# A change to a kernel

A Trainium2 kernel in raw Bass. Each change is traced through the code before it is run; then its result is given, and at the end why.

## The inputs

The reference program's inputs, by name, type and shape:

~~~text
x: float32 [16, 128, 256]
ctx_2048: float32 [16, 128, 256]
mask_BxS2_if1: int32 [16, 128]
L0_attn_W_to_kv: float32 [64, 256]
L0_attn_W_compress: float32 [32, 64]
L0_attn_ln_gamma: float32 [32]
L0_attn_ln_beta: float32 [32]
L0_attn_W_q_comp: float32 [32, 32]
L0_attn_W_kv_comp: float32 [64, 32]
L0_attn_W_comp2lat: float32 [64, 32]
L0_attn_W_out_res: float32 [256, 64]
L0_attn_b_out_res: float32 [256]
L0_xattn_w_q: float32 [256, 256]
L0_xattn_w_k: float32 [64, 256]
L0_xattn_w_v: float32 [64, 256]
L0_xattn_w_o: float32 [256, 256]
L0_xattn_b_o: float32 [256]
L0_ffn_gate_weight: float32 [32, 256]
L0_ffn_gate_up_proj: float32 [32, 192, 256]
L0_ffn_down_proj: float32 [32, 256, 96]
~~~

## The kernel

This version passes the check below. Parts that the changes do not touch are left out, as marked.

~~~python
import itertools
import concourse.bass as bass
from concourse import mybir
from contextlib import ExitStack
NB, P, D = 16, 128, 256
KC = D // P
NE, NI, TOP = 32, 96, 8
SENT = 7
NG, HG, HD = 8, 4, 8
GD = NG * HD
DL, DC = 64, 32
QR = GD // 2
CR = 3 * QR
KR = CR + 1
MR = KR + NG
BIG = 1e30
EPS = 1e-5
KEEP = 0.8
H = 64
VW = 66
VP = P + 16
NTOK = NB * P
SLOTS = NTOK // P
NFULL = NTOK * SENT // P
# ... lines 25 to 31 stand in the diff
NLATE = NBLK - NA
DUMMY = NE * (SLOTS + 1)
REG = SLOTS + 1
ROW = D + NE + TOP + 1
PITCH = 304
NRING = 5
# ... lines 38 to 44 stand in the diff
C1 = 3 * P + 4 * DC + NG
C2 = P + NE + NE + NFULL + SLOTS + NE + 4 + TOP + NB + 1
PERIOD = 18.74
AT = {
    "PE": {"r4": -3.9, "r6": 0.5, "r7": 3.5, "kv": 5.8, "r8": 6.8, "r9": 7.9, "r11": 9.9, "r12": 11.9, "kT": 11.0, "r13": 15.3,
           "wqs": 16, "r15": 18.5, "r16": 20.4, "r17": 23.7, "r17b": 25.7, "mx0": 27.1, "mx1": 27.7, "mx2": 28.4, "mx3": 29.2, "mx4": 30.1, "mx5": 31,
           "c": 32.9, "sm": 34.4, "s0": 34.5, "s1": 35.6, "s2": 36.1, "s3": 36.6, "s4": 36.8, "s5": 37.6, "pv0": 38.9, "pv1": 40.2,
           "vt": 43.5, "oT": 46.6, "wo": 50.8, "xT": 56.9, "lg": 58.0, "rk": 62.9, "la1": 74.5 + (SEEN - 1) * PERIOD,
           "la2": 80 + (SEEN - 1) * PERIOD, "la3": 86.2 + (SEEN - 1) * PERIOD},
    "ACT": {"mk": -7, "r7": 5.7, "kv": 6.3, "r8": 7.3, "r10": 8.2, "r11": 9.3, "r12": 12, "kT": 11.5, "r15": 18.9, "r16": 21.4,
           "r17": 24.6, "r17b": 26.4, "c": 33.8, "s0": 34.9, "s1": 36.4, "s2": 37, "s3": 37.6, "s4": 38.1, "s5": 39.4, "pv1": 41.8,
           "oT": 46.9, "xT": 57.8, "g1": 60.1},
    "DVE": {"r1": -17.3, "mi": -9.85, "r4": -3.1, "r5": -1.5, "r6": 1.1, "r7": 4.8, "mk": 6, "kv": 7.6, "r9": 8.6, "r10": 14.1, "r13": 16.1,
           "wqc": 17, "r16": 22.2, "mx0": 27.9, "mx1": 28.6, "mx2": 29.3, "mx3": 30.2, "mx4": 31, "mx5": 31.5,
            "vt": 43.5, "wo": 51.8, "n3": 55.7, "g1": 58.7, "g2": 60.6, "g3": 61.3, "g4": 61.5, "g5": 61.8, "g6": 62.1,
           "po": 62.9, "g7": 64, "g8": 73.7, "g9": 74.2, "g10": 75.2, "g11": 75.4, "g12": 75.6, "g13": 75.8, "la1": 77.4 + (SEEN - 1) * PERIOD,
           "la2": 83 + (SEEN - 1) * PERIOD, "la3": 86.5 + (SEEN - 1) * PERIOD},
    "POOL": {"r1": -12, "r4": -2.2, "r7": 3.9, "r13": 17.4, "kL": 29.5, "r17": 46.3, "wo": 51.5, "xT": 60, "sc0": 74.6, "sc1": 77.4, "sc2": 80.5,
           "sc3": 82.6, "sc4": 84.5, "sc5": 86.4, "sc6": 87.7},
    "SP": {"ldx": -6.0, "ldc": -2.0, "n3": 42.5, **{f"w{n}": 25.0 + 12.0 * n for n in range(10)}}}
ONCE = {"mi", "mk", "wqs", "wqc", "la1", "la2", "la3"} | {f"w{n}" for n in range(10)}
PAIR0, PAIR = 47.1, 3.2
SOON = {"g7": (0, -1.2, 0), **{f"g{n}": (-6, -10.6, -12.5) for n in range(8, 14)}, **{f"sc{k}": (-5, -9.26 + 1.1 * k - (0, 2.8, 5.9, 8, 9.9, 11.8, 13.1)[k], -11 + 1.1 * k - (0, 2.8, 5.9, 8, 9.9, 11.8, 13.1)[k]) for k in range(SENT)}}
END = {
    "PE": {"oT": 46.9, "wo": 50.1, "xT": 53.3, "lg": 56.5, "rk": 59.7},
    "ACT": {"oT": 47.3, "xT": 53.6, "g1": 57},
    "DVE": {"wo": 50.6, "n3": 52.2, "g1": 56.9, "g2": 57.9, "g3": 58, "g4": 58.1, "g5": 58.2, "po": 60.3, "g6": 61, "g7": 61.1},
    "POOL": {"r17": 28.5, "wo": 51.3}}
PAIRS = {
    "PE": {"T0": 41.5, "T1": 41.6, "G0": 45.2, **{f"P{q}": PAIR0 + PAIR * q for q in range(EARLY)}, "cn": 59.8, "pk": 63},
    "ACT": {"xt0": 42, "xt1": 42.1, "th0": 46.6, **{f"P{q}": PAIR0 + 0.4 + PAIR * q for q in range(EARLY)}},
    "DVE": {**{f"me{q}": PAIR0 - 2.7 + PAIR * q for q in range(EARLY + 1)}, "me0": 44.2, **{f"ab{q}": PAIR0 - 0.3 + PAIR * q for q in range(EARLY + 1)}, "ab0": 47,
            "cn": 60.5, "pl": 63.8},
    "POOL": {"st0": 56, "st1": 57.5, "st2": 59, "st3": 60.5, "st4": 65.2},
    "SP": {}}
def when(engine, step, at, b):
    if b == NB - 1 and step in END.get(engine, {}):
        at = END[engine][step]
    elif b >= SEEN and step in SOON:
        at += SOON[step][b - SEEN]
    return at + PERIOD * b
ORDER = {e: [(s, b) for _, s, b in sorted([(when(e, s, at, b), s, b) for s, at in steps.items() for b in range(NB) if s not in ONCE or b == 0]
                                          + [(at + PERIOD * (NB - 1), s, 0) for s, at in PAIRS[e].items()])] for e, steps in AT.items()}
ENDING = [(s, NB - 1) for s in ("oT", "wo", "xT", "lg", "rk")]
# ... lines 89 to 94 left out
def decoder_kernel(nc, x, xT, ctxT, maskT, wgu, wd, gateT, wtokv, wcompT, woutresT, wc2l, wqkv, gb, bout, bo,
# ... lines 96 to 98 left out
    with ExitStack() as ctx:
# ... lines 100 to 141 left out
        x2 = sb("x2", [P, NB, D])
        ctx_all = sb("ctx_all", [P, 2 * D])
        ctx_sb = [ctx_all[:, p * D:(p + 1) * D].rearrange("p (k n) -> p k n", k=KC) for p in range(2)]
        mcol = sb("mcol", [P, NB], i32)
        padcol = sb("padcol", [P, NB])
# ... lines 147 to 163 left out
        KA = [KA_all[:, p * NG * P:(p + 1) * NG * P].rearrange("p (g m) -> p g m", g=NG) for p in range(2)]
        va, vaL = two("va", [P, 2 * VP]), two("vaL", [P, 2 * VP])
        va_g = [v[:, :].rearrange("p (n w) -> p n w", n=2)[:, :, 0:P].rearrange("p n (k c) -> p n k c", c=32) for v in va]
        vaL_g = [v[:, :].rearrange("p (n w) -> p n w", n=2)[:, :, 0:P].rearrange("p n (i k c) -> p n i k c", k=2, c=32) for v in vaL]
        NM = sb("NM", [P, 4, 32])
        PT = sb("PT", [P, NG, HG, P])
        KL = sb("KL", [P, NG * H], f32r)
        VC = sb("VC", [P, 2, HG, P])
        rdx = two("rdx", [P, NG * HG])
        rowb = two("rowb", [P, PITCH])
        nlmax = [one(), one()]
        ev, mr1, mr2 = two("ev", [P, NE + TOP]), sb("mr1", [P, NE + TOP]), sb("mr2", [P, NE + TOP])
        e8, e7, kept, out8, e8k = (sb(n, [P, TOP]) for n in ("e8", "e7", "kept", "out8", "e8k"))
        tot, rtot, ksum, rk = (one() for _ in range(4))
        cum = [sb(f"cum{n}", [P, 2 * TOP]) for n in range(4)]
        M16, Msum = two("M16", [P, NE], bf16), two("Msum", [P, NE], bf16)
        ce0, pt = sb("ce0", [P, NE]), sb("pt", [P, NE])
        idx = two("idx", [P, TOP], i32)
        stack, seen4 = sb("stack", [P, 5 * NE], bf16), sb("seen4", [P, 4 * NE], bf16)
        cc, jnk = sb("cc", [P, 3]), con[:, P:P + 5 * SLOTS].rearrange("p (n s) -> p n s", n=5)
        ge, oh = con[:, P + 5 * SLOTS:P + 5 * SLOTS + NLATE], sb("oh", [P, NLATE])
        begun, old, whole, low, nmine, excl, incl, v2, vr, taken = (one() for _ in range(10))
        NPICK = 2 * NLATE
        pick, pickp = sb("pick", [P, NPICK]), sb("pickp", [P, NE])
        found = pool_a[:, 8 * PITCH:8 * PITCH + NPICK]
        tbl_i = sb("tbl_i", [P, PADS_AT + NE], i32)
        tbl_f, mine = sb("tbl_f", [P, NBLK]), sb("mine", [P, NBLK])
        pad = sb("pad", [P, PITCH])
        xblk = [u.rearrange("p (j d) -> p j d", j=2) for u in [pool_a[:, n * 2 * PITCH:(n + 1) * 2 * PITCH] for n in range(4)]
                + [u[:, :, :, :].rearrange("p a t c -> p (a t c)")[:, 0:2 * PITCH].bitcast(f32) for u in qN]]
        flat, room = PT[:, :, :, :].rearrange("p s h n -> p (s h n)"), iter(range(0, 4096, 2 * NI))
        def shared(n):
            return [flat[:, at:at + n] for at in (next(room) for _ in range(2))]
        dst_all = sb("dst_all", [P, 2 * NDST], i32)
        kjnk, ksl, dst = con[:, 3 * P - 4 * TOP:3 * P].rearrange("p (n k) -> p n k", n=4), two("ksl", [P, 2]), [dst_all[:, 2 * n:2 * n + 2] for n in range(NDST)]
        wjnk, wsl = con[:, 3 * P:3 * P + 4 * NE].rearrange("p (a e) -> p a e", a=4), two("wsl", [P, 2])
        th, av, hv = ([u.rearrange("p (j n) -> p j n", j=2) for u in shared(2 * NI)] for _ in range(3))
        xTb = [flat[:, at:at + 2 * D].rearrange("p (j d) -> p j d", j=2) for at in (1536, 2048)]
        yb = [flat[:, at:at + 2 * D].rearrange("p (j d) -> p j d", j=2) for at in (2560, 3072, 3584)] + [wq_sb[:, :, :], ctx_all[:, :].rearrange("p (j d) -> p j d", j=2), sb("yb5", [P, 2, D])[:, :, :]]
        hTb = [VC[0:NI, n, 0:2, :] for n in range(2)]
        spent = wgu_sb[:, :, :, :].rearrange("p k e n -> p (k e n)")
        NFIN = 5
        fin = [pool_a[:, 18 * D - SENT * D:]] + [u[:, 0:SENT * D].bitcast(f32) for u in (KA_all, Q2_all)] + [spent[:, n * SENT * D:(n + 1) * SENT * D] for n in range(2)]
# ... lines 207 to 213 stand in the diff
        END_PS = bank[7][:, :]
        def ring_bank(use, b):
            if (use, b) in ENDING:
                return END_PS
            return RING[TURN[use, b] % NRING]
        PER = dict(Q2=2, Q3c=2, qT=2, mx=6, rmax=6, s=6, e=6, pv=2, cu=4, gu=2, keep=2, mr1=2, e8=2, fsum=4)
        names = ("wsum w_tok w_first w_kv w_small w_more wgu wd setup_v setup_g setup_p folded zw "
                 "cen mv1 xeps c mvc rsc chat chatT chT qkv rc rsn qk v_sb qkT qkT_sb "
                 "ss smax p rden pT pT_sb oT oT_sb o1 x1 mv2 rs2 x1b x1nT x1nT_sb q qh ql qT Q2 "
                 "kv klo va vl kl kT KA pc tokrow pad padded "
                 "mx rmax cT Q3c s e pv vc vt rdx on oT2 oT2_sb wo x2 ve mv3 rs3 x2n "
                 "xT xT_sb lg nlmax eall e8 mr1 M16 rtot cu keep e8k mr2 ce0 rk ce rnk pt p8 idx ms "
                 "tab snap grp cums pick lists "
                 "XT xtc gu th av bv hT hts Y yc w k dst fsum fadd").split()
        S = {n: ctx.enter_context(nc.semaphore("s_" + n)) for n in names}
        def several(name, n):
            S[name] = [ctx.enter_context(nc.semaphore(f"s_{name}{k}")) for k in range(n)]
        for name, n in (("rest", 2), ("x_in", 2), ("xT_in", 2), ("ctx_in", 2), ("sc", 2), ("bl", FEED), ("pr", FEED), ("fin", NFIN), ("out", 4)):
            several(name, n)
        def nth(name, b, k=1):
            return b * PER.get(name, 1) + k
        def landed(b, n=1):
            return 16 * n * (b // 2 + 1)
        def stored(eng, q):
            eng.wait_ge(S["pr"][q % FEED], 32 * (q // FEED) + 16 * BLOCKS[q])
        block = ctx.enter_context(nc.Block())
        def schedule(engine, steps):
            for step, b in ORDER[engine]:
                steps[step](b)
        @block.sync
        def _(sp):
            def small(name, *loads):
                for dst, src in loads:
                    sp.dma_start(dst, src).then_inc(S[name], 16)
            def ldx_both(b):
                sp.dma_start(xin[b % 2][:, :], x[b]).then_inc(S["x_in"][b % 2], 16)
                sp.dma_start(xinT[b % 2].rearrange("p (k n) -> p k n", k=KC), xT[b]).then_inc(S["xT_in"][b % 2], 16)
            def ldx(b):
                if b >= 2:
                    sp.wait_ge(S["x1"], nth("x1", b - 2))
                if b != 1:
                    ldx_both(b)
                if b == 0:
# ... lines 257 to 291 left out
            sp.wait_ge(S["x1b"], NB)
            sp.wait_ge(S["x1nT"], NB)
            kept = []
            four, blk = [sp.alloc_register(f"four{n}") for n in range(4)], {}
            def load_four(at, most):
                sp.load(four, tbl_i[0:1, at:at + 4])
                return [sp.snap(r, min_val=0, max_val=most) for r in four]
            for q in range(NPAIR):
                if 2 * q == NA:
                    sp.wait_ge(S["lists"], 4)
                    sp.wait_ge(S["padded"], 16 * (NE + 1))
                    for p in range(2):
                        sp.wait_ge(S["sc"][p], 16 * SENT * NB // 2)
                if q % 2 == 0:
                    blk = load_four(ROWS_AT + 2 * q, NE * REG * P)
                if q == 4:
                    sp.wait_ge(S["qT"], nth("qT", NB - 1, 2))
# ... lines 309 to 319 left out
                if q - 11 in FETCH:
                    store(FETCH[q - 11])
                    kept.append(FETCH[q - 11])
            for b in range(NB):
                if b not in kept:
                    store(b)
            for n in range(4):
                sp.wait_ge(S["out"][n], 16 * NB // 4)
        @block.gpsimd
        def _(pool):
# ... lines 330 to 357 left out
            gp.memset(stack[:, 0:NE], 0.0).then_inc(S["setup_g"], 1)
# ... lines 359 to 362 left out
            gp.memset(Msum[1][:, :], 0.0).then_inc(S["setup_g"], 1)
# ... lines 364 to 394 left out
            def xT(b):
# ... lines 396 to 399 left out
                if b == 0:
                    gp.tensor_copy(pad[:, ROW - 1:ROW], tok8[:, NB:NB + 1]).then_inc(S["pad"], 1)
# ... lines 402 to 423 left out
        def _(act):
# ... lines 425 to 431 left out
            def mk(_):
                act.wait_ge(S["w_first"], 16)
                for p in range(2):
                    copy(Q2[p][CR:KR, :, :, :, :].rearrange("p f a h n -> p (f a h n)"), own8[CR:KR, 0:1].to_broadcast([1, 2 * HG * P]))
# ... lines 436 to 459 left out
            def r16(b):
                act.wait_ge(S["q"], nth("q", b))
                act.wait_ge(S["rs2"], nth("rs2", b))
                ac.activation(qN[b % 2][:, :, 0:2, :], R_PS[b % 2][:, 0:D].rearrange("p (a c) -> p a c", c=QR).unsqueeze(2).to_broadcast([P, HG * 2, 2, QR]),
# ... lines 464 to 471 left out
            def kv(b):
                o = ring_bank("kv", b)
                act.wait_ge(S["kv"], nth("kv", b))
                copy(kN3[b % 2][:, :, 0:3:2, :], o[:, 0:GD].rearrange("p (f c) -> p f c", f=2).unsqueeze(2).to_broadcast([P, 2, 2, QR]))
# ... lines 476 to 495 left out
            def c(b):
                act.wait_ge(S["cT"], nth("cT", b))
                for half in (1, 0):
                    for pair in range(2):
                        at = 32 * (2 * half + pair)
                        last = copy(Q2[b % 2][CR:MR, :, half, 2 * pair:2 * pair + 2, :].rearrange("p f h n -> p f (h n)"),
                                    ring_bank("c", b)[at:at + 1 + NG, 0:P].unsqueeze(1).to_broadcast([1 + NG, 2, P]))
# ... lines 503 to 505 left out
                    act.wait_ge(S["s"], nth("s", b, i + 1))
                    if b > 0 and i % 3 == 0:
                        act.wait_ge(S["pv"], nth("pv", b - 1, i // 3 + 1))
                    ac.activation(PT[:, i, :, :].rearrange("p h n -> p (h n)"), ring_bank(f"s{i}", b)[:, :], ACT.Exp,
                                  scale=float(HD) ** -0.5).then_inc(S["e"], 1)
                return f
            def pv(b):
                act.wait_ge(S["pv"], nth("pv", b, 2))
                if b >= 2:
                    act.wait_ge(S["vt"], nth("vt", b - 2))
                copy(VC[:, b % 2, :, :].rearrange("p h n -> p (h n)"), V_PS[:, :]).then_inc(S["vc"], 1)
            def oT_(b):
                act.wait_ge(S["oT2"], nth("oT2", b))
                copy(oT2[b % 2][:, :], ring_bank("oT", b)[:, 0:D]).then_inc(S["oT2_sb"], 1)
            def xT(b):
                act.wait_ge(S["xT"], nth("xT", b))
                copy(xTs[b % 2][:, :], ring_bank("xT", b)[:, 0:D]).then_inc(S["xT_sb"], 1)
            def g1(b):
                if b == 0:
                    act.wait_ge(S["setup_g"], 19)
                act.wait_ge(S["nlmax"], nth("nlmax", b))
                ac.activation(ev[b % 2][:, 0:NE], ring_bank("lg", b)[:, 0:NE], ACT.Exp, bias=nlmax[b % 2][:, :]).then_inc(S["eall"], 1)
            def xt(q):
                act.wait_ge(S["XT"], nth("XT", q))
                if q >= 2:
                    act.wait_ge(S["gu"], nth("gu", q - 2, 2))
                copy(xTb[q % 2][:, 0:BLOCKS[q], :], XT_PS[q % 2][:, 0:BLOCKS[q] * D].rearrange("p (j d) -> p j d", d=D)).then_inc(S["xtc"], 1)
            def tanh(q):
                act.wait_ge(S["gu"], nth("gu", q, BLOCKS[q]))
                if q >= 2:
                    act.wait_ge(S["av"], nth("av", q - 2))
                ac.activation(th[q % 2][:, 0:BLOCKS[q], :], GU_PS[q % 2][:, 0:4 * NI].rearrange("p (j n) -> p j n", j=2)[:, 0:BLOCKS[q], 0:NI], ACT.Tanh, scale=0.5).then_inc(S["th"], 1)
            def hts(q):
                act.wait_ge(S["hT"], nth("hT", q))
                if q >= 2:
                    act.wait_ge(S["Y"], nth("Y", q - 2))
                copy(hTb[q % 2][:, 0:BLOCKS[q], :], HT_PS[q][0:NI, 0:BLOCKS[q] * P].rearrange("p (j n) -> p j n", n=P)).then_inc(S["hts"], 1)
            def yc(q):
                act.wait_ge(S["Y"], nth("Y", q))
                if q >= FEED:
                    stored(act, q - FEED)
                copy(yb[q % FEED][:, 0:BLOCKS[q], :], Y_PS[q % 2][:, 0:BLOCKS[q] * D].rearrange("p (j d) -> p j d", d=D)).then_inc(S["yc"], 1)
            def fetch(b):
                epoch = sum(last < b for last in EPOCH)
# ... lines 550 to 565 stand in the diff
                if q + 1 < NPAIR:
                    tanh(q + 1)
                if q > 0:
                    yc(q - 1)
                hts(q)
                if q - 1 in FETCH:
                    fetch(FETCH[q - 1])
            schedule("ACT", {"xt0": lambda _: xt(0), "xt1": lambda _: xt(1), "th0": lambda _: tanh(0), **{f"P{q}": lambda _, q=q: pair(q) for q in range(EARLY)},
                      "mk": mk, "r7": r7, "r8": r8, "r10": r10, "r11": r11, "r12": r12, "r15": r15, "r16": r16, "r17": q_rows(0), "r17b": q_rows(1),
                      "kv": kv, "kT": kT, "c": c, **{f"s{i}": s_(i) for i in range(6)}, "pv1": pv,
                      "oT": oT_, "xT": xT, "g1": g1})
            for q in range(EARLY, NPAIR):
# ... lines 578 to 584 stand in the diff
            v = nc.vector
            def stats(ln, src, sm, b):
                v.bn_stats(st[ln][b % 2][:, :], src)
                dve.drain()
                v.bn_aggr(mv[ln][b % 2][:, :], st[ln][b % 2][:, :]).then_inc(S[sm], 1)
            def normal(ln, o, src, b):
                return v.tensor_scalar(o, src, mv[ln][b % 2][:, 0:1], rstd[ln][b % 2][:, :], ALU.subtract, ALU.mult)
            dve.wait_ge(S["w_tok"], 2 * 16)
            v.reduce_sum(l_sum, l_tokv, AX).then_inc(S["cen"], 1)
            dve.wait_ge(S["cen"], 1)
            v.scalar_tensor_tensor(l_cent, l_sum.to_broadcast([DL, D]), -1.0 / D, l_tokv, ALU.mult, ALU.add).then_inc(S["cen"], 1)
            def mi(_):
                dve.wait_ge(S["w_small"], 5 * 16)
                v.tensor_tensor(l_outres, l_outres, l_tokv, ALU.add).then_inc(S["setup_v"], 1)
                dve.wait_ge(S["w_first"], 16)
                v.tensor_scalar(nident[:, :], ident, -BIG, None, ALU.mult).then_inc(S["setup_v"], 1)
                v.tensor_copy(identr[:, :], ident).then_inc(S["setup_v"], 1)
                v.tensor_copy(causalr[:, :], causal).then_inc(S["setup_v"], 1)
                v.tensor_copy(causTr[:, :], causalT)
                for p in range(2):
                    v.tensor_scalar(kN[p][:, :, KR:MR], ident[:, 0:2 * NG].rearrange("p (f g) -> p f g", f=2), 0.0, 1.0, ALU.mult, ALU.add)
                v.tensor_copy(causHr[0:H, :], causal[0:H, 0:H])
                v.tensor_copy(causHr[H:P, :], causal[H:P, H:P])
                v.tensor_copy(causLr[0:H, :], causalT[0:H, 0:H])
                v.tensor_copy(causLr[H:P, :], causalT[H:P, H:P]).then_inc(S["setup_v"], 1)
            def mk(_):
                dve.wait_ge(S["w_kv"], 2 * 16)
                v.tensor_scalar(padcol[:, :], mcol[:, :], 0.0, -BIG, ALU.is_equal, ALU.mult).then_inc(S["pc"], 1)
            def r1(b):
                dve.wait_ge(S["x_in"][b % 2], landed(b))
                stats("ln1", xin[b % 2][:, :], "mv1", b)
            def r4(b):
                dve.wait_ge(S["c"], nth("c", b))
                stats("lnc", R_PS[b % 2][:, 0:DC], "mvc", b)
            def r5(b):
                dve.wait_ge(S["rsc"], nth("rsc", b))
                normal("lnc", chat[b % 2][:, :], R_PS[b % 2][:, 0:DC], b).then_inc(S["chat"], 1)
            def r6(b):
                if b == 0:
                    dve.wait_ge(S["setup_g"], 6)
                dve.wait_ge(S["chatT"], nth("chatT", b))
                v.tensor_scalar(chT[b % 2][0:DC, :], R_PS[b % 2][0:DC, 0:P], gb_sb[:, 0:1], gb_sb[:, 1:2], ALU.mult, ALU.add).then_inc(S["chT"], 1)
            def r7(b):
                dve.wait_ge(S["qkv"], nth("qkv", b))
# ... lines 629 to 644 left out
            def wq_centred(_):
                dve.wait_ge(S["wsum"], 1)
                v.scalar_tensor_tensor(wq_sb[:, :, :], V_PS[:, 0:D].unsqueeze(1).to_broadcast([P, KC, D]), -1.0 / D, wq_sb[:, :, :], ALU.mult, ALU.add).then_inc(S["wsum"], 1)
# ... lines 648 to 651 left out
            def kv(b):
# ... lines 653 to 655 left out
                v.tensor_copy(kN[b % 2][:, :, CR:KR], padcol[:, b:b + 1].unsqueeze(1).to_broadcast([P, 2, 1]))
# ... lines 657 to 673 left out
            def on(b):
                heads = ring_bank("vt", b)[:, :].rearrange("p (h s c) -> p s h c", h=HG, s=NG)
                rd = rdx[b % 2][:, :].rearrange("p (s h) -> p s h", h=HG).unsqueeze(3)
# ... lines 677 to 679 left out
                v.tensor_tensor(o_nat[b % 2][:, :].rearrange("p (s h d) -> p s h d", s=NG, h=HG), heads[:, :, :, 0:HD],
                                rd.to_broadcast([P, NG, HG, HD]), ALU.mult).then_inc(S["on"], 1)
            def wo_(b):
                dve.wait_ge(S["wo"], nth("wo", b))
                dve.wait_ge(S["x1b"], nth("x1b", b))
                v.tensor_tensor(x2[:, b, :], ring_bank("wo", b)[:, 0:D], x2[:, b, :], ALU.add).then_inc(S["x2"], 1)
                dve.wait_ge(S["x2"], nth("x2", b))
                stats("ln3", x2[:, b, :], "mv3", b)
            def n3(b):
                dve.wait_ge(S["rs3"], nth("rs3", b))
                if b >= 2:
                    dve.wait_ge(S["sc"][b % 2], landed(b - 2, SENT))
                normal("ln3", rowb[b % 2][:, 0:D], x2[:, b, :], b).then_inc(S["x2n"], 1)
            def g1(b):
                if b == 0:
                    dve.wait_ge(S["w_more"], 5 * 16)
                    v.tensor_copy(strict16[:, :], strict).then_inc(S["setup_v"], 1)
                    v.tensor_copy(base16[:, :], base).then_inc(S["setup_v"], 1)
                dve.wait_ge(S["lg"], nth("lg", b))
                v.tensor_reduce(nlmax[b % 2][:, :], ring_bank("lg", b)[:, 0:NE], AX, ALU.max, negate=True).then_inc(S["nlmax"], 1)
            def g2(b):
                dve.wait_ge(S["eall"], nth("eall", b))
                v.max(e8[:, :], ev[b % 2][:, 0:NE]).then_inc(S["e8"], 1)
                dve.wait_ge(S["e8"], nth("e8", b, 1))
                if b == 0:
                    dve.wait_ge(S["setup_g"], 25)
                v.tensor_copy(e7[:, 0:SENT], e8[:, 0:SENT]).then_inc(S["e8"], 1)
            def g3(b):
                dve.wait_ge(S["e8"], nth("e8", b, 2))
                v.match_replace(mr1[:, :], e7[:, :], ev[b % 2][:, :], -9.0).then_inc(S["mr1"], 1)
                v.reduce_sum(tot[:, :], e8[:, :], AX).then_inc(S["mr1"], 1)
            def g4(b):
                dve.wait_ge(S["mr1"], nth("mr1", b, 1))
                v.tensor_scalar(M16[b % 2][:, :], mr1[:, 0:NE], -7.0, None, ALU.is_lt).then_inc(S["M16"], 1)
                dve.wait_ge(S["mr1"], nth("mr1", b, 2))
                v.reciprocal(rtot[:, :], tot[:, :]).then_inc(S["rtot"], 1)
            def g5(b):
                dve.wait_ge(S["rtot"], nth("rtot", b))
                v.tensor_scalar(cum[0][:, TOP:], e8[:, :], rtot[:, :], None, ALU.mult).then_inc(S["cu"], 1)
                dve.wait_ge(S["M16"], nth("M16", b))
                if b == SEEN:
                    dve.wait_ge(S["tab"], 1)
                v.tensor_tensor(Msum[b % 2][:, :], Msum[(b + 1) % 2][:, :], M16[b % 2][:, :], ALU.add).then_inc(S["ms"], 1)
                if b in EPOCH or b + 1 == SEEN:
# ... lines 724 to 730 stand in the diff
            def sums(n):
                def f(b):
                    by = 2 ** n
                    dve.wait_ge(S["cu"], nth("cu", b, n + 1))
                    v.tensor_tensor(cum[n + 1][:, TOP:], cum[n][:, TOP:], cum[n][:, TOP - by:2 * TOP - by], ALU.add).then_inc(S["cu"], 1)
                return f
            def g9(b):
                dve.wait_ge(S["cu"], nth("cu", b, 4))
                v.scalar_tensor_tensor(kept[:, :], cum[3][:, TOP - 1:2 * TOP - 1], KEEP, e8[:, :], ALU.is_lt, ALU.mult,
                                       accum_out=ksum[:, :]).then_inc(S["keep"], 1)
                v.tensor_scalar(out8[:, :], cum[3][:, TOP - 1:2 * TOP - 1], KEEP, -5.0, ALU.is_ge, ALU.mult).then_inc(S["keep"], 1)
            def g10(b):
                dve.wait_ge(S["keep"], nth("keep", b, 2))
                v.tensor_tensor(e8k[:, :], out8[:, :], kept[:, :], ALU.add).then_inc(S["e8k"], 1)
                v.reciprocal(rk[:, :], ksum[:, :]).then_inc(S["rk"], 1)
            def g11(b):
                dve.wait_ge(S["e8k"], nth("e8k", b))
                v.match_replace(mr2[:, :], e8k[:, :], ev[b % 2][:, :], -9.0).then_inc(S["mr2"], 1)
            def g12(b):
                dve.wait_ge(S["mr2"], nth("mr2", b))
                v.scalar_tensor_tensor(ce0[:, :], mr2[:, 0:NE], -7.0, ev[b % 2][:, 0:NE], ALU.is_lt, ALU.mult).then_inc(S["ce0"], 1)
            def g13(b):
                dve.wait_ge(S["ce0"], nth("ce0", b))
                dve.wait_ge(S["rk"], nth("rk", b))
                v.tensor_scalar(rowb[b % 2][:, D:D + NE], ce0[:, :], rk[:, :], 0.5, ALU.mult, ALU.mult).then_inc(S["ce"], 1)
            def po(b):
                dve.wait_ge(S["rnk"], nth("rnk", b))
                if b == NB - 1:
                    dve.wait_ge(S["tab"], 4)
                v.tensor_tensor(pt[:, :], ring_bank("rk", b)[:, 0:NE], M16[b % 2][:, :], ALU.mult).then_inc(S["pt"], 1)
                dve.wait_ge(S["pt"], nth("pt", b))
                v.max(rowb[b % 2][:, D + NE:D + NE + TOP], pt[:, :]).then_inc(S["p8"], 1)
                dve.wait_ge(S["p8"], nth("p8", b))
                v.tensor_scalar(idx[b % 2][:, :], rowb[b % 2][:, D + NE:D + NE + TOP], -1.0, None, ALU.add).then_inc(S["idx"], 1)
            def blocks_up_to(o, n, col):
                v.scalar_tensor_tensor(jnk[:, n, :], iota_s, cc[:, col:col + 1], ones[:, 0:SLOTS], ALU.is_le, ALU.mult, accum_out=o[:, :]).then_inc(S["grp"], 1)
            def chosen(n):
                v.tensor_scalar(ge[:, 0:n], iota_i[:, 0:n], excl[:, :], None, ALU.is_ge).then_inc(S["cums"], 1)
            def picked(n):
                v.tensor_scalar(pick[:, 0:n], oh[:, 0:n], ecol, None, ALU.mult).then_inc(S["pick"], 1)
                v.scalar_tensor_tensor(pick[:, n:2 * n], iota_i[:, 0:n], v2[:, :], oh[:, 0:n], ALU.add, ALU.mult).then_inc(S["pick"], 1)
            def listed(a, n, f):
                v.tensor_copy(tbl_i[:, a:a + n], f[:, 0:n])
# ... lines 774 to 803 left out
            def late_read(q):
# ... lines 805 to 808 left out
                elif q == LATE[1]:
# ... lines 810 to 812 left out
            def late_list(q):
                if q == LATE[0]:
                    dve.wait_ge(S["cums"], 6)
                    dve.wait_ge(S["grp"], 13)
                    v.tensor_tensor(incl[:, :], excl[:, :], nmine[:, :], ALU.add).then_inc(S["cums"], 1)
                    v.scalar_tensor_tensor(v2[:, :], low[:, :], eblk, excl[:, :], ALU.add, ALU.subtract).then_inc(S["cums"], 1)
                    chosen(NLATE)
                    dve.wait_ge(S["cums"], 9)
                    v.scalar_tensor_tensor(oh[:, :], iota_i[:, 0:NLATE], incl[:, :], ge[:, :], ALU.is_lt, ALU.mult).then_inc(S["cums"], 1)
                    dve.wait_ge(S["cums"], 10)
                    picked(NLATE)
                elif q == LATE[1]:
                    dve.wait_ge(S["cums"], 11)
                    listed(NA, NLATE, found)
            def meta(q):
                if q == 0:
                    dve.wait_ge(S["lists"], 2)
                dve.wait_ge(S["bl"][q % FEED], 32 * (q // FEED) + 16 * BLOCKS[q])
                if 2 * q == NA:
                    dve.wait_ge(S["lists"], 5)
                if q >= 2:
                    dve.wait_ge(S["bv"], nth("bv", q - 2))
                for j in range(BLOCKS[q]):
                    i = 2 * q + j
                    last = v.scalar_tensor_tensor(wjnk[:, 2 * (q % 2) + j, :], iota_e, tbl_f[:, i:i + 1], xblk[q % FEED][:, j, D:D + NE], ALU.is_equal, ALU.mult,
                                                  accum_out=wsl[q % 2][:, j:j + 1])
                last.then_inc(S["w"], 1)
                for j in range(BLOCKS[q]):
                    i = 2 * q + j
                    last = v.scalar_tensor_tensor(kjnk[:, 2 * (q % 2) + j, :], xblk[q % FEED][:, j, D + NE:D + NE + TOP], mine[:, i:i + 1], iota_k, ALU.is_equal, ALU.mult,
                                                  accum_out=ksl[q % 2][:, j:j + 1])
                last.then_inc(S["k"], 1)
                dve.wait_ge(S["k"], nth("k", q))
                if q >= NDST:
                    stored(dve, q - NDST)
                v.tensor_tensor(dst[q % NDST][:, 0:BLOCKS[q]], ksl[q % 2][:, 0:BLOCKS[q]], xblk[q % FEED][:, 0:BLOCKS[q], ROW - 1], ALU.add).then_inc(S["dst"], 1)
            def ab(q):
                halves = GU_PS[q % 2][:, 0:4 * NI].rearrange("p (j n) -> p j n", j=2)
                dve.wait_ge(S["th"], nth("th", q))
                v.scalar_tensor_tensor(av[q % 2][:, 0:BLOCKS[q], :], th[q % 2][:, 0:BLOCKS[q], :], 1.0, halves[:, 0:BLOCKS[q], 0:NI], ALU.add, ALU.mult).then_inc(S["av"], 1)
                dve.wait_ge(S["av"], nth("av", q))
                dve.wait_ge(S["w"], nth("w", q))
                if q >= 2:
                    dve.wait_ge(S["hT"], nth("hT", q - 2))
                for j in range(BLOCKS[q]):
                    last = v.scalar_tensor_tensor(hv[q % 2][:, j, :], av[q % 2][:, j, :], wsl[q % 2][:, j:j + 1], halves[:, j, NI:2 * NI], ALU.mult, ALU.mult)
# ... lines 859 to 865 stand in the diff
            def other_sums(b):
                f = fin[place(b)]
                if b >= 4:
                    dve.wait_ge(S["out"][b % 4], 16 * (b // 4))
                dve.wait_ge(S["fsum"], nth("fsum", b, 2))
                v.tensor_tensor(total[b % 4], two_rows[:, 0:D], two_rows[:, D:], ALU.add).then_inc(S["fsum"], 1)
                dve.wait_ge(S["fsum"], nth("fsum", b, 3))
                v.tensor_tensor(total[b % 4], total[b % 4], f[:, 6 * D:], ALU.add).then_inc(S["fsum"], 1)
                dve.wait_ge(S["fsum"], nth("fsum", b, 4))
                v.tensor_tensor(total[b % 4], total[b % 4], x2[:, b, :], ALU.add).then_inc(S["fadd"], 1)
            def cn(_):
                dve.wait_ge(S["tab"], 4)
                v.tensor_scalar(cc[:, 0:2], END_PS[:, 64:66], float(P - 1), None, ALU.add).then_inc(S["grp"], 1)
                dve.wait_ge(S["grp"], 8)
                v.tensor_tensor(vr[:, :], cc[:, 0:1], erow, ALU.add).then_inc(S["grp"], 1)
                blocks_up_to(begun, 3, 0)
                blocks_up_to(old, 4, 1)
                dve.wait_ge(S["grp"], 11)
                v.tensor_scalar(pickp[:, :], diag, vr[:, :], None, ALU.mult).then_inc(S["pick"], 1)
                v.scalar_tensor_tensor(nmine[:, :], begun[:, :], old[:, :], taken[:, :], ALU.subtract, ALU.subtract).then_inc(S["grp"], 1)
                v.tensor_tensor(low[:, :], old[:, :], taken[:, :], ALU.add).then_inc(S["grp"], 1)
            def pl(_):
                dve.wait_ge(S["tab"], 5)
                v.tensor_copy(tbl_i[:, PADS_AT:], END_PS[:, 96:96 + NE]).then_inc(S["lists"], 1)
            schedule("DVE", {"la1": la1, "la2": la2, "la3": la3, "mi": mi, "mk": mk, "r1": r1, "r4": r4, "r5": r5, "r6": r6, "r7": r7, "r9": r9, "r10": r10, "r13": r13, "wqc": wq_centred, "r16": r16,
                      "kv": kv, **{f"mx{u}": mx(u) for u in range(6)}, "vt": on, "wo": wo_, "n3": n3,
                      "g1": g1, "g2": g2, "g3": g3, "g4": g4, "g5": g5, **{f"g{6 + n}": sums(n) for n in range(3)}, "g9": g9, "g10": g10, "g11": g11,
# ... lines 893 to 899 stand in the diff
                v.tensor_tensor(two_rows[:, 0:D], two_rows[:, 0:D], two_rows[:, D:], ALU.add).then_inc(S["fsum"], 1)
                dve.wait_ge(S["fsum"], so_far + 2)
# ... lines 902 to 914 stand in the diff
                if EARLY < q + 1 < NPAIR:
# ... lines 916 to 931 stand in the diff
            t = nc.tensor
            pe.wait_ge(S["cen"], 2)
            for k in range(KC):
                last = t.matmul(V_PS[:, k * DC:(k + 1) * DC], l_cent[:, k * P:(k + 1) * P], l_comp, start=True, stop=True)
            last.then_inc(S["setup_p"], 1)
            def halves(o, src):
                for k in range(KC):
                    last = t.transpose(o[:, k * P:(k + 1) * P], src[:, k * P:(k + 1) * P], ident)
                return last
            def product(o, xT, w):
                for k in range(KC):
                    last = t.matmul(o, xT[:, k * P:(k + 1) * P], w[:, k, :], start=k == 0, stop=k == KC - 1)
                return last
            def ring(use, b):
                if (use, b) in ENDING:
                    if use == "oT":
                        vacated(4)
                    return END_PS
                n = TURN[use, b]
                if n >= NRING:
                    step, of = USES[n - NRING]
                    name, k = READ[step]
                    pe.wait_ge(S[name], nth(name, of, k))
                return RING[n % NRING]
            def r4(b):
                if b == 0:
                    pe.wait_ge(S["folded"], 1)
                elif b >= 2:
                    pe.wait_ge(S["Q2"], nth("Q2", b - 2, 2))
                pe.wait_ge(S["xT_in"][b % 2], landed(b))
                product(R_PS[b % 2][:, 0:DC], xinT[b % 2], wc).then_inc(S["c"], 1)
                if b == 0:
                    pe.wait_ge(S["setup_v"], 5)
                    t.matmul(V_PS[0:DC, 0:D], l_c2l, l_outres, start=True, stop=True).then_inc(S["setup_p"], 1)
            def r6(b):
                if b == 0:
                    pe.wait_ge(S["w_first"], 16)
                pe.wait_ge(S["chat"], nth("chat", b))
                t.transpose(R_PS[b % 2][0:DC, 0:P], chat[b % 2][:, :], ident).then_inc(S["chatT"], 1)
            def r7(b):
                if b == 0:
                    pe.wait_ge(S["w_small"], 5 * 16)
                pe.wait_ge(S["chT"], nth("chT", b))
                t.matmul(R_PS[b % 2][:, 0:5 * DC], chT[b % 2][:, :], wqkv_sb[:, :], start=True, stop=True).then_inc(S["qkv"], 1)
# ... lines 976 to 1035 left out
            def mx(u):
# ... lines 1037 to 1039 left out
                def f(b):
# ... lines 1041 to 1045 left out
                    if pair < 2:
                        t.matmul(o[:, :], queries(b, 1, pair), keys.rearrange("p g m -> p (g m)"), start=True, stop=False)
                        last = t.matmul(o[:, :].rearrange("p (g m) -> p g m", g=HG)[:, :, H:], nident[:, :], causHr[:, :].unsqueeze(1).to_broadcast([P, HG, H]),
                                        start=False, stop=True)
                    else:
                        t.matmul(o[:, :].rearrange("p (a m) -> p a m", m=H), nident[:, :], causHr[:, :].unsqueeze(1).to_broadcast([P, 2 * HG, H]),
# ... lines 1052 to 1060 left out
            def masked(i, b):
                o = ring(f"s{i}", b)
                later = causTr[:, H:] if i % 3 < 2 else causLr[:, :]
                t.matmul(o[:, :].rearrange("p (a n) -> p a n", n=H), nident[:, :], later.unsqueeze(1).to_broadcast([P, 2 * HG, H]),
# ... lines 1065 to 1128 left out
            def rk_(b):
# ... lines 1130 to 1137 left out
                t.matmul(o[:, 0:NE], ones16[:, :], Msum[(b + 1) % 2][:, :], start=False, stop=False)
                t.matmul(o[:, 0:NE], ones16[:, :], base16[:, :], start=False, stop=True).then_inc(S["rnk"], 1)
            def counts(o):
                t.matmul(o[:, 0:1], stack[:, NE:], ones16[:, 0:1], start=True, stop=True)
                return t.matmul(o[:, 1:2], stack[:, 0:4 * NE], ones16[:, 0:1], start=True, stop=True)
            def la1(_):
                o = ring("la1", 0)
                pe.wait_ge(S["snap"], 3)
# ... lines 1146 to 1172 left out
            def late(q):
# ... lines 1174 to 1177 left out
                elif q == LATE[1]:
# ... lines 1179 to 1188 left out
            def gu(q, j):
                i = 2 * q + j
                if j == 0:
# ... lines 1192 to 1194 left out
                    elif q == 0:
                        pe.wait_ge(S["vc"], nth("vc", NB - 1))
# ... lines 1197 to 1202 left out
            def hT_(q):
# ... lines 1204 to 1206 left out
                elif q <= EARLY + 1:
                    pe.wait_ge(S["hts"], nth("hts", q - 1))
                elif q == EARLY + 2:
# ... lines 1210 to 1237 left out
            def cn(_):
                pe.wait_ge(S["snap"], 5)
# ... lines 1240 to 1258 left out
def shape_constants(np):
# ... lines 1260 to 1286 left out
    d[:, at + 4 + TOP:] = (np.arange(NB + 1)[None, :] * P + p[:, None]) * SENT
    return c, d
def kernel(**inputs):
# ... lines 1290 to 1301 left out
    arrays = {
        "x": a["x"],
        "xT": a["x"].transpose(0, 2, 1).reshape(NB, KC, P, P).transpose(0, 2, 1, 3),
        "ctxT": a["ctx_2048"].transpose(0, 2, 1).reshape(NB, KC, P, P).transpose(0, 2, 1, 3),
# ... lines 1306 to 1314 left out
        "gb": np.stack([a["L0_attn_ln_gamma"], a["L0_attn_ln_beta"]], 1),
# ... lines 1316 to 1326 left out
    out = nc.dram_tensor("out_d", (NB, P, D), mb.dt.float32, kind="ExternalOutput").ap()
# ... lines 1328 to 1330 left out
~~~

## The check

Each version is built for the chip and then run in the instruction-level simulator with its race detector on. The run must end, and the outputs must be finite and agree with the reference within bounds. A version can fail by a data race, a semaphore race, a deadlock, NaN or inf, wrong values, a read of memory that it has not written, or a refusal by the build. The simulator fills memory that was never written with NaN and refuses most reads of bytes that still belong to an earlier tile.

## Change 1, to the kernel above

~~~diff
--- before.py
+++ after.py
@@ -25,7 +25,8 @@
 NBLK = NFULL + NE
 NPAIR = NBLK // 2
 BLOCKS = [2] * (NPAIR - 1) + [1]
-EPOCH = (5, 10, 13, 15)
+EPOCH = (8, 12, 14, 15)
+LASTS = 1
 SEEN = 13
 NA = 56
 EARLY = 5
@@ -38,7 +39,7 @@
 PADS = {q: range(4 * (q - 10) // 2, 4 * (q - 10) // 2 + 4) for q in range(10, 26, 2)}
 ROWS_AT, PADS_AT = 144, 288
 DONE = [(max(NA + NE, SENT * (last + 1) + NE) + 1) // 2 for last in EPOCH]
-FETCH = {**{45 + 2 * b: b for b in range(6)}, **{57 + 2 * b: 6 + b for b in range(5)}, **{67 + 2 * b: 11 + b for b in range(3)}}
+FETCH = {**{49 + 3 * b // 2: b for b in range(9)}, **{63 + 3 * b // 2: 9 + b for b in range(4)}, **{70 + b: 13 + b for b in range(2)}}
 LATE = (6, 8)
 FEED = 6
 NDST = 8
@@ -207,7 +208,7 @@
         total = [wo_sb[:, 0, :], wo_sb[:, 1, :]] + [VC[:, n, 2:4, :].rearrange("p h n -> p (h n)") for n in range(2)]
         two_rows = sb("two_rows", [P, 2 * D])[:, :]
         def place(b):
-            return b % 3 if b < NB - 2 else 3 + b - (NB - 2)
+            return b % 3 if b < NB - LASTS else 3 + b - (NB - LASTS)
         bank = [ctx.enter_context(nc.psum_tensor(f"bank{n}", [P, 512], f32)) for n in range(8)]
         R_PS, V_PS, RING = bank[0:2], bank[2], bank[3:8]
         XT_PS, GU_PS, HT_PS, Y_PS = bank[0:2], bank[2:4], [bank[4 if q <= EARLY or q % 2 == 0 else 7] for q in range(NPAIR)], bank[5:7]
@@ -550,16 +551,16 @@
                 if b == 0 or EPOCH[epoch - 1] == b - 1:
                     for q in range(DONE[epoch] - FEED, DONE[epoch]):
                         stored(act, q)
-                if 3 <= b < NB - 2:
+                if 3 <= b < NB - LASTS:
                     act.wait_ge(S["fsum"], nth("fsum", b - 3, 4))
-                elif b >= NB - 2:
+                elif b >= NB - LASTS:
                     act.wait_ge(S["Y"], nth("Y", NPAIR - 1))
                 part = parts[b * P * SENT:(b + 1) * P * SENT, :].rearrange("(p k) d -> p (k d)", k=SENT)
-                if b < NB - 2:
+                if b < NB - LASTS:
                     act.dma_start(fin[place(b)], part).then_inc(S["fin"][place(b)], 16)
                 else:
                     act.dma_start(fin[place(b)][:, 0:4 * D], part[:, 0:4 * D]).then_inc(S["fin"][place(b)], 16)
-                    act.dma_start(fin[place(b)][:, 4 * D:], part[:, 4 * D:]).then_inc(S["rest"][b - (NB - 2)], 16)
+                    act.dma_start(fin[place(b)][:, 4 * D:], part[:, 4 * D:]).then_inc(S["rest"][b - (NB - LASTS)], 16)
             def pair(q):
                 if q + 2 < NPAIR:
                     xt(q + 2)
@@ -578,7 +579,7 @@
                 pair(q)
             yc(NPAIR - 1)
             fetch(FETCH[NPAIR - 1])
-            for b in range(NB - 2, NB):
+            for b in range(NB - LASTS, NB):
                 fetch(b)
         @block.vector
         def _(dve):
@@ -724,7 +725,7 @@
                     dve.wait_ge(S["ms"], nth("ms", b))
                     if b + 1 == SEEN:
                         v.tensor_copy(seen4[:, :].rearrange("p (k e) -> p k e", k=4), Msum[b % 2][:, :].unsqueeze(1).to_broadcast([P, 4, NE]))
-                        v.tensor_copy(stack[:, 3 * NE:].rearrange("p (k e) -> p k e", k=2), Msum[b % 2][:, :].unsqueeze(1).to_broadcast([P, 2, NE])).then_inc(S["snap"], 1)
+                        v.tensor_copy(stack[:, 2 * NE:].rearrange("p (k e) -> p k e", k=3), Msum[b % 2][:, :].unsqueeze(1).to_broadcast([P, 3, NE])).then_inc(S["snap"], 2)
                     else:
                         g = EPOCH.index(b)
                         v.tensor_copy(stack[:, (g + 1) * NE:(g + 2) * NE], Msum[b % 2][:, :]).then_inc(S["snap"], 1)
@@ -859,7 +860,7 @@
                 last.then_inc(S["bv"], 1)
             def first_sums(b):
                 f = fin[place(b)]
-                dve.wait_ge(S["fin"][place(b)], 16 * (b // 3 + 1 if b < NB - 2 else 1))
+                dve.wait_ge(S["fin"][place(b)], 16 * (b // 3 + 1 if b < NB - LASTS else 1))
                 v.tensor_tensor(two_rows, f[:, 0:2 * D], f[:, 2 * D:4 * D], ALU.add).then_inc(S["fsum"], 1)
                 dve.wait_ge(S["fsum"], nth("fsum", b, 1))
                 v.tensor_tensor(two_rows, two_rows, f[:, 4 * D:6 * D], ALU.add).then_inc(S["fsum"], 1)
@@ -893,7 +894,7 @@
                       "g12": g12, "g13": g13, "po": po, "cn": cn, "pl": pl,
                              **{f"me{q}": lambda _, q=q: meta(q) for q in range(EARLY + 1)}, **{f"ab{q}": lambda _, q=q: ab(q) for q in range(EARLY + 1)}})
             def last_sums(b):
-                f, so_far = fin[place(b)], nth("fsum", NB - 2, 5 * (b - (NB - 2)))
+                f, so_far = fin[place(b)], nth("fsum", NB - LASTS, 5 * (b - (NB - LASTS)))
                 dve.wait_ge(S["fin"][place(b)], 16)
                 v.tensor_tensor(two_rows, f[:, 0:2 * D], f[:, 2 * D:4 * D], ALU.add).then_inc(S["fsum"], 1)
                 dve.wait_ge(S["fsum"], so_far + 1)
@@ -902,13 +903,13 @@
                 dve.wait_ge(S["out"][b % 4], 16 * (b // 4))
                 v.tensor_tensor(total[b % 4], two_rows[:, 0:D], x2[:, b, :], ALU.add).then_inc(S["fsum"], 1)
                 dve.wait_ge(S["fsum"], so_far + 3)
-                dve.wait_ge(S["rest"][b - (NB - 2)], 16)
+                dve.wait_ge(S["rest"][b - (NB - LASTS)], 16)
                 v.tensor_tensor(total[b % 4], total[b % 4], f[:, 4 * D:5 * D], ALU.add).then_inc(S["fsum"], 1)
                 dve.wait_ge(S["fsum"], so_far + 4)
                 v.tensor_tensor(total[b % 4], total[b % 4], f[:, 5 * D:6 * D], ALU.add).then_inc(S["fsum"], 1)
                 dve.wait_ge(S["fsum"], so_far + 5)
                 v.tensor_tensor(total[b % 4], total[b % 4], f[:, 6 * D:], ALU.add).then_inc(S["fadd"], 1)
-            summed = []
+            summed, begun_sums = [], []
             for q in range(EARLY, NPAIR):
                 if EARLY < q + 1 < NPAIR:
                     meta(q + 1)
@@ -916,16 +917,18 @@
                     ab(q + 1)
                 late_read(q)
                 late_list(q)
-                if q - 3 in FETCH:
-                    first_sums(FETCH[q - 3])
                 if q - 4 in FETCH:
                     other_sums(FETCH[q - 4])
                     summed.append(FETCH[q - 4])
+                if q - 3 in FETCH:
+                    first_sums(FETCH[q - 3])
+                    begun_sums.append(FETCH[q - 3])
             for b in range(NB):
-                if b not in summed and b < NB - 2:
+                if b not in begun_sums and b < NB - LASTS:
                     first_sums(b)
+                if b not in summed and b < NB - LASTS:
                     other_sums(b)
-            for b in range(NB - 2, NB):
+            for b in range(NB - LASTS, NB):
                 last_sums(b)
         @block.tensor
         def _(pe):
~~~

### Trace

1. The diff, hunk by hunk.
   - `EPOCH` becomes (8, 12, 14, 15) and `LASTS = 1` is new. This moves `DONE` and the snapshot columns of `stack`.
   - `FETCH` gets new keys.
   - `place(b)` sends only batch 15 beyond the three rotating `fin` buffers.
   - `fetch` on ACT uses `LASTS` for its waits, its split DMA and the `rest` index.
   - The ACT tail loop fetches only batch 15.
   - The snapshot in g5 at b = 12 writes three columns of `stack` and adds 2 to `snap`.
   - `first_sums` and `last_sums` change their counts on `fin`, `fsum` and `rest`.
   - The DVE loop now puts `other_sums` before `first_sums` and adds `begun_sums`.

2. Constants. NFULL = 2048*7/128 = 112, NBLK = 144, NPAIR = 72, NLATE = 88. `DONE` is (max(88, 7(last+1)+32)+1)//2. Last 8 gives 95, so 48. Last 12 gives 123, so 62. Last 14 gives 137, so 69. Last 15 gives 144, so 72.
   `FETCH` keys: b0..8 at 49, 50, 52, 53, 55, 56, 58, 59, 61; b9..12 at 63, 64, 66, 67; b13 and b14 at 70, 71. There are no duplicate keys, and `FETCH[NPAIR - 1]` exists and is 14. Batches 0..14 plus the tail 15 are all fetched once.

3. Snapshots. Is any column of `stack` left unwritten at la1? b = 8 has g = 0 and writes column 1, `snap` 1. b = 12 satisfies both `b in EPOCH` and `b + 1 == SEEN`. The first branch runs and writes columns 2, 3 and 4: `stack[:, 2 * NE:]` is 96 wide and is viewed as k=3. Epoch index 1 needs column 2, which is Msum at b = 12, the very value copied. `snap` goes 1 + 2 = 3, which meets `pe.wait_ge(S["snap"], 3)`. b = 14 writes column 3 and b = 15 column 4, so `snap` reaches 5, as cn waits.
   `seen4` carries no increment but precedes the incrementing copy on the strict-FIFO Vector queue. A compute increment of 2 is unusual: the Trainium skill's overview lists compute semaphores as incremented by 1. Nothing printed shows the builder refusing 2, so some risk remains.

4. Could DVE overwrite a column while PE reads it for la1? The first later write is now at b = 14, and g5 at b = 13 waits `tab` 1 beforehand on the same queue. The old write came at b = 13, behind that same wait. The new one is later still.

5. Does `DONE` cover every block of an epoch? Early blocks number NA = 56. If all 56 belong to epoch 0, its last block lies below 7*9+32 = 95. If some belong to later epochs, every whole epoch-0 block is already taken, and at most 32 partial ones follow: 88. The maximum covers both. Thirteen seen batches give 91 blocks' worth of rows, at least 59 whole, so 56 exist. The list-building lines are partly left out; the printed `begun - old - taken` agrees with the new columns.

6. ACT waits in `fetch`. Batch 0 is fetched in pair(50), after yc(49), and waits stores 42..47. Batch 9: `EPOCH[0] == 8`, in pair(64) after yc(63), waits 56..61. Batch 13: `EPOCH[1] == 12`, in pair(71) after yc(70), waits 63..68. Batch 14 needs no new stores. Batch 15: `EPOCH[2] == 14`, waits 66..71 after yc(71). Each awaited store has its source copy issued earlier, so no cycle arises here. Could a later store on the same `pr` semaphore fill an earlier count? For 42 and 48 share slot 0, but yc(48) already waited stored(42). The pairs 43/49, 56/62, 57/63, 63/69 and 64/70 close likewise.

7. Reuse of `fin`. Batches 0..14 rotate over three buffers, each fetch from b = 3 waiting `fsum` 4(b-3)+4, which is the last read of `f`. Batch 14 now uses fin[2], behind batch 11: count 48. Its `fin` wait is 16*(14//3+1) = 80, with loads 2, 5, 8, 11, 14 making five. Batch 12 and 13 also give 80. Batch 15 has place 3 in `spent`, gated by `Y` for pair 71, and waits 16 on fin[3] and 16 on rest[0].

8. The spacing of one between keys: does `first_sums(b+1)` destroy `two_rows` before `other_sums(b)` reads it? At q = 53 the order is other_sums(0), then first_sums(1). At q = 54 comes other_sums(1), and first_sums(2) follows at q = 55. At q = 67: other_sums(9), then first_sums(10). The read of `two_rows` is waited on through the third `fsum` count before the next overwrite. The swap of the two blocks is what closes this.

9. Counts at the end. The loop's last trip, q = 71, completes batch 12; q - 3 reaches 68, so `begun_sums` and `summed` both hold 0..12. The tail runs first and other for 13 and 14, giving `fsum` 60. `so_far` = nth("fsum", 15, 0) = 60, and last_sums waits 61..65. This matches.

10. ACT against DVE. Up to batch 12, fetch(b) sits in pair(key+1), after tanh(key+2); batch 13 is in pair(71) and batch 14 follows yc(71), both after tanh(71). The sum of b-3 sits at DVE trip key(b-3)+4, after ab(key(b-3)+5). No cycle requires key(b) - key(b-3) >= 3. The differences are 4 (53-49), 5, 4, 5, 5, 5, 5, 5, 5, 4 (67-63), 6, 5. All hold.

11. DVE against SP through `out`. other_sums(4) is at DVE trip 59 and needs store(0), at SP trip 49+11 = 60. That now lies one trip ahead of DVE. DVE trip 59 has already passed meta(60), whose `bl` wait needs pair 60's load, so SP has reached trip 60. Batches 5, 6, 7 and 8 need SP trips 61, 63, 64, 66 at DVE trips 60, 62, 63, 65: the same one-trip relation. Batches 9, 10 and 11: SP 67, 69, 70 at DVE 67, 68, 70. Batch 12 needs store(8), which SP issues after its loop and whose `fadd` came at DVE trip 65. SP's own stores wait on sums seven trips older. Lines 309 to 319 are left out; the bound rests on pair q's load preceding the printed store of trip q.

12. Final drains. `kept` holds 0..7, the rest follow in order, and each `out` semaphore gets four stores, 64. last_sums(15) waits out[3] at 48, from batches 3, 7, 11.

13. Weighing. Every changed count agrees with its producers, and the late-epoch coverage holds. The riskiest new access is first_sums(b+1) writing `two_rows` in the trip that finishes batch b, and it is closed by placing `other_sums` first with its `fsum` waits. What remains is the increment of 2 and the unprinted SP lines. The forecast is a pass.

Verdict before the run: it passes the check (chance of passing: 85 in 100).

### Result

The version passed the check. It also gave the right result on a Trainium2 chip.

## Why change 1 passed

A near version deadlocked:

~~~text
DeadlockException: Deadlock detected!
simulate(): machine quiescent with 9 timeline(s) still parked — deadlock:
  Core 0: DVE waits for an instruction of its own.
  Core 0: DVE is stuck at I-7616 (TensorTensor, kernel.py:866): s_fsum (Sem219) is 3 and must be >= 5. DVE I-7616 (TensorTensor, kernel.py:866) would add 1, but DVE is stuck at it; 61 more instructions would add to it.
  Core 0: PL is stuck at I-2951 (EventSemaphore, just before kernel.py:418): s_yc (Sem215) is 54 and must be >= 55. ACT I-4794 (Activation, kernel.py:430) would add 1, but comes 6 instructions after I-4785, where ACT is stuck; 17 more instructions would add to it.
[cut]
~~~

From that version to this one:

~~~diff
--- before.py
+++ after.py
@@ -910,5 +910,5 @@
                 dve.wait_ge(S["fsum"], so_far + 5)
                 v.tensor_tensor(total[b % 4], total[b % 4], f[:, 6 * D:], ALU.add).then_inc(S["fadd"], 1)
-            summed = []
+            summed, begun_sums = [], []
             for q in range(EARLY, NPAIR):
                 if EARLY < q + 1 < NPAIR:
@@ -918,12 +918,14 @@
                 late_read(q)
                 late_list(q)
-                if q - 3 in FETCH:
-                    first_sums(FETCH[q - 3])
                 if q - 4 in FETCH:
                     other_sums(FETCH[q - 4])
                     summed.append(FETCH[q - 4])
+                if q - 3 in FETCH:
+                    first_sums(FETCH[q - 3])
+                    begun_sums.append(FETCH[q - 3])
             for b in range(NB):
+                if b not in begun_sums and b < NB - LASTS:
+                    first_sums(b)
                 if b not in summed and b < NB - LASTS:
-                    first_sums(b)
                     other_sums(b)
             for b in range(NB - LASTS, NB):
~~~

The tightest place is the pair of consecutive keys in `FETCH`, such as 49 and 50. At trip q = 53 both tests hold: `q - 4` gives batch 0 and `q - 3` gives batch 1. Batch 0 has by then added only its first two counts to `fsum`.

In this version `other_sums(FETCH[q - 4])` runs first and takes `fsum` from 2 to 4. Then `first_sums(1)` adds the fifth, and its wait `nth("fsum", b, 1)`, which is 5, is met.

The near version ran `first_sums(1)` first. Its first add made `fsum` 3, and its second add waited for 5. The two missing adds stood later in the same DVE stream, in `other_sums(0)`. The message says exactly this: "s_fsum (Sem219) is 3 and must be >= 5", and "DVE waits for an instruction of its own". The Pool wait on `s_yc` is likely a consequence.

The rule comes from the code: `nth` counts `fsum` strictly batch by batch, so the adds must be issued in that order. In the kernel before the change every key was odd, so `q - 3` and `q - 4` never both hit, and the old order was harmless. `begun_sums` changes nothing with these keys, since both lists end as 0..12. This version also passed on the chip.

The trace in hindsight. Step 8 decided it: the swap puts batch b's last adds before batch b+1's first. It asked only whether `two_rows` is overwritten; the old order would also have deadlocked on `fsum`, as the near version did.

Step 10 is false in one number: "4, 5, 4, 5, 5, 5, 5, 5, 5, 4, 6, 5". The fifth difference, batch 7 behind batch 4, is 59 - 55 = 4. The bound of 3 still holds.

Step 11 rested on left-out lines, namely who raises `bl` and what SP's trip contains. Step 5 leaned on left-out list building. The result settles that the build accepts the increment of 2 on `snap`, doubted in step 3, and that neither place failed in these runs.

To carry over. When software-pipelined steps share one counting semaphore and the spacing of their keys is tightened, find the first trip in which two stages meet and check that the engine issues their adds in the order the waits count.
